# Finer-grained loads of the sorted expert rows (per-part semaphores), a three-deep SiLU buffer, and fewer ScalarE waits in the expert phase

A Trainium2 kernel in raw Bass, reviewed for correctness before it was run.

## The reference

~~~python
import numpy as np
import jax
import jax.numpy as jnp
def _softmax(x, axis=-1):
    return jax.nn.softmax(x, axis=axis)
def _gelu(x):
    return jax.nn.gelu(x, approximate=True)
def _silu(x):
    return jax.nn.silu(x)
def _sigmoid(x):
    return jax.nn.sigmoid(x)
def _layernorm(x, axis=-1, eps=1e-05):
    m = jnp.mean(x, axis=axis, keepdims=True)
    v = jnp.var(x, axis=axis, keepdims=True)
    return (x - m) / jnp.sqrt(v + eps)
def _scatter_add(tgt, idx, src, axis=0):
    return tgt.at[idx].add(src)
def _segment_sum(src, seg, n):
    return jax.ops.segment_sum(src, seg, n)
kernel_name = 'mk_sandwich_d1_jaxref_r8_e8cfbd'
def setup_inputs(seed: int=0):
    np.random.seed(seed)
    _w = jnp.asarray
    def _L0_attn_setup():
        import jax, jax.numpy as jnp
        import numpy as np
        NUM_HEADS = 16
        key = jax.random.key(seed)
        ks = jax.random.split(key, 11)
        B, S, D = (4, 128, 128)
        M = 128
        hd = D // NUM_HEADS
        s = 0.02
        return {'x': jax.random.normal(ks[0], (B, S, D), jnp.float32), 'Wq': jax.random.normal(ks[1], (D, D), jnp.float32) * s, 'bq': jax.random.normal(ks[2], (D,), jnp.float32) * s, 'Wk': jax.random.normal(ks[3], (D, D), jnp.float32) * s, 'bk': jax.random.normal(ks[4], (D,), jnp.float32) * s, 'Wv': jax.random.normal(ks[5], (D, D), jnp.float32) * s, 'bv': jax.random.normal(ks[6], (D,), jnp.float32) * s, 'Wo': jax.random.normal(ks[7], (D, D), jnp.float32) * s, 'bo': jax.random.normal(ks[8], (D,), jnp.float32) * s, 'rel_k': jax.random.normal(ks[9], (2 * M + 1, hd), jnp.float32), 'rel_v': jax.random.normal(ks[10], (2 * M + 1, hd), jnp.float32)}
    _L0_attn_in = _L0_attn_setup()
    def _L0_ffn_setup():
        import jax, jax.numpy as jnp
        import numpy as np
        E = 16
        H = 128
        F = 256
        TOP_K = 1
        B, S = (2, 128)
        key = jax.random.key(seed)
        ks = jax.random.split(key, 7)
        s = 0.02
        return {'hidden_states': jax.random.normal(ks[0], (B, S, H), jnp.float32), 'w_router': jax.random.normal(ks[1], (E, H), jnp.float32) * s, 'gate_up_proj': jax.random.normal(ks[2], (E, H, 2 * F), jnp.float32) * s, 'down_proj': jax.random.normal(ks[3], (E, F, H), jnp.float32) * s, 'w_gate': jax.random.normal(ks[4], (F, H), jnp.float32) * s, 'w_up': jax.random.normal(ks[5], (F, H), jnp.float32) * s, 'w_down': jax.random.normal(ks[6], (H, F), jnp.float32) * s}
    _L0_ffn_in = _L0_ffn_setup()
    _d = {'L0_attn_x': _L0_attn_in['x'], 'L0_attn_Wq': _L0_attn_in['Wq'], 'L0_attn_bq': _L0_attn_in['bq'], 'L0_attn_Wk': _L0_attn_in['Wk'], 'L0_attn_bk': _L0_attn_in['bk'], 'L0_attn_Wv': _L0_attn_in['Wv'], 'L0_attn_bv': _L0_attn_in['bv'], 'L0_attn_Wo': _L0_attn_in['Wo'], 'L0_attn_bo': _L0_attn_in['bo'], 'L0_attn_rel_k': _L0_attn_in['rel_k'], 'L0_attn_rel_v': _L0_attn_in['rel_v'], 'L0_ffn_w_router': _L0_ffn_in['w_router'], 'L0_ffn_gate_up_proj': _L0_ffn_in['gate_up_proj'], 'L0_ffn_down_proj': _L0_ffn_in['down_proj'], 'L0_ffn_w_gate': _L0_ffn_in['w_gate'], 'L0_ffn_w_up': _L0_ffn_in['w_up'], 'L0_ffn_w_down': _L0_ffn_in['w_down']}
    _x0 = _d['L0_attn_x']
    _d['L0_attn_x'] = jax.random.normal(jax.random.fold_in(jax.random.key(seed), 1), (16, 512, 128), dtype=_x0.dtype)
    del _x0
    return _d
def reference(L0_attn_x, L0_attn_Wq, L0_attn_bq, L0_attn_Wk, L0_attn_bk, L0_attn_Wv, L0_attn_bv, L0_attn_Wo, L0_attn_bo, L0_attn_rel_k, L0_attn_rel_v, L0_ffn_w_router, L0_ffn_gate_up_proj, L0_ffn_down_proj, L0_ffn_w_gate, L0_ffn_w_up, L0_ffn_w_down):
    def _L0_attn_ref(x, Wq, bq, Wk, bk, Wv, bv, Wo, bo, rel_k, rel_v):
        import jax, jax.numpy as jnp
        import numpy as np
        NUM_HEADS = 16
        B, S, D = x.shape
        H = NUM_HEADS
        hd = D // H
        M = (rel_k.shape[0] - 1) // 2
        def proj(W, b):
            return (x @ W.T + b).reshape(B, S, H, hd).transpose(0, 2, 1, 3)
        q = proj(Wq, bq)
        k = proj(Wk, bk)
        v = proj(Wv, bv)
        r = jnp.arange(S)
        idx = jnp.clip(r[None, :] - r[:, None], -M, M) + M
        rpk = rel_k[idx]
        rpv = rel_v[idx]
        content = jnp.einsum('bhqd,bhkd->bhqk', q, k)
        relative = jnp.einsum('bhqd,qkd->bhqk', q, rpk)
        scores = (content + relative) / jnp.sqrt(jnp.float32(hd))
        w = jax.nn.softmax(scores, axis=-1)
        out = jnp.einsum('bhqk,bhkd->bhqd', w, v) + jnp.einsum('bhqk,qkd->bhqd', w, rpv)
        out = out.transpose(0, 2, 1, 3).reshape(B, S, D)
        return out @ Wo.T + bo
    def _L0_ffn_ref(hidden_states, w_router, gate_up_proj, down_proj, w_gate, w_up, w_down):
        import jax, jax.numpy as jnp
        import numpy as np
        E = 16
        H = 128
        F = 256
        TOP_K = 1
        B, S = (2, 128)
        b, s, h = hidden_states.shape
        x = hidden_states.reshape(-1, h)
        logits = x @ w_router.T
        _, top_idx = jax.lax.top_k(logits, TOP_K)
        mask = jax.nn.one_hot(top_idx, E, dtype=logits.dtype).sum(axis=1)
        scores = jax.nn.sigmoid(logits) * mask
        masked_inputs = scores.T[:, :, None] * x[None, :, :]
        gate_up = jnp.einsum('eth,ehf->etf', masked_inputs, gate_up_proj)
        gate, up = jnp.split(gate_up, 2, axis=-1)
        expert_out = jnp.einsum('etf,efh->eth', up * jax.nn.silu(gate), down_proj)
        shared = jax.nn.silu(x @ w_gate.T) * (x @ w_up.T) @ w_down.T
        out = shared + expert_out.sum(axis=0)
        return out.reshape(b, s, h)
    x = L0_attn_x
    x = x + _layernorm(_L0_attn_ref(_layernorm(x, axis=-1), L0_attn_Wq, L0_attn_bq, L0_attn_Wk, L0_attn_bk, L0_attn_Wv, L0_attn_bv, L0_attn_Wo, L0_attn_bo, L0_attn_rel_k, L0_attn_rel_v), axis=-1)
    x = x + _layernorm(_L0_ffn_ref(_layernorm(x, axis=-1), L0_ffn_w_router, L0_ffn_gate_up_proj, L0_ffn_down_proj, L0_ffn_w_gate, L0_ffn_w_up, L0_ffn_w_down), axis=-1)
    return x
_drawn_inputs = setup_inputs
def setup_inputs(seed=0):
    import zlib
    import numpy as np
    out = dict(_drawn_inputs(seed))
    spreads = {}
    factors = {'L0_attn_bq': 3.688, 'L0_attn_Wk': 4.338, 'L0_attn_bk': 8.0}
    for name, (base, spread) in spreads.items():
        noise = np.random.default_rng([zlib.crc32(name.encode()), seed]).standard_normal(out[name].shape)
        drawn = base * np.exp(spread * noise) if base else spread * noise
        out[name] = jnp.asarray(drawn.astype(out[name].dtype))
    for name, factor in factors.items():
        out[name] = (out[name] * factor).astype(out[name].dtype)
    return out
~~~

## The kernel before

This version passed the check below.

Parts that the change does not touch are left out, as marked.

~~~python
from contextlib import ExitStack
import math
import concourse.bass as bass
import numpy as np
from concourse import mybir
F32 = mybir.dt.float32
F16 = mybir.dt.float16
I32 = mybir.dt.int32
U32 = mybir.dt.uint32
ACT = mybir.ActivationFunctionType
ALU = mybir.AluOpType
AX = mybir.AxisListType
B, S, D = 16, 512, 128
H, HD = 16, 8
M = 128
NP = B // 2
P = 128
NT = S // P
E, F = 16, 256
TOK = B * S
TILES = TOK // P
UNITS = 2 * NP
SORTED = TILES + E
EPS = 1e-5
NU, NS, NB = 4, 4, 8
TERMS = ((0, 0), (0, 1), (1, 0))
ROWS_TERM = 3 * HD
ROWS_HEAD = ROWS_TERM + 2
ROWS_REL = NU * ROWS_TERM
ROWS_CON = 4 * ROWS_HEAD
NE8 = 8
SLOTS = 2 * NT * NT * NS
MAXSCALE = 2.0 ** -14
XMAX = 12.0
TWICE_MAXROW = float(np.array([-1.0 / MAXSCALE] * 2, np.float16).view(np.float32)[0])
# ... lines 36 to 38 left out
RUN = 4
GROUP_Q = NE8 * RUN
GROUPS_T = P // GROUP_Q
BEYOND_R = GROUP_Q - RUN + M
BEYOND_L = 1 - M
EDGE = S - BEYOND_R
PLAIN_AT, LEFT_AT, KN_W = EDGE, EDGE + S, 2 * EDGE + S
def near_keys(k):
# ... lines 47 to 49 left out
    return q0 + BEYOND_L, S, PLAIN_AT + q0 + BEYOND_L
def query_of(four):
    return GROUP_Q * (four % GROUPS_T) + RUN * (four // GROUPS_T)
Z_W, Z_0 = 384, 255
WHOLE_ARRAY = (slice(0, P),)
COLUMN_TILES = tuple(slice(32 * c, 32 * c + 32) for c in range(4))
def attention(nc, out, x, Wq, bq, Wk, bk, Wv, bv, Wo, bo, rel_k, rel_v, w_router, gate_up, down, w_gate, w_up, w_down):
    ctx = ExitStack()
    outer = ExitStack()
    def dram(name, shape, dt):
        return nc.dram_tensor(name, shape, dt, kind="Internal").ap()
# ... lines 61 to 71 left out
    with outer:
        def osb(name, shape, dt):
            return outer.enter_context(nc.sbuf_tensor(name, shape, dt))
# ... lines 75 to 80 left out
        WE = osb("WE", [P, E, 2 * F + 2 * D], F32)
        c15 = osb("c15", [P, NT], F32)
        power = osb("power", [P, NT], F32)
        moe_sem = {n: outer.enter_context(nc.semaphore(n)) for n in MOE_SEMS.split()}
# ... lines 85 to 100 left out
def attention_phase(nc, ctx, a):
# ... lines 102 to 107 left out
    def sb(name, shape, dt=F32):
        return ctx.enter_context(nc.sbuf_tensor(name, shape, dt))
    def pb(name, shape, dt=F32):
        return ctx.enter_context(nc.psum_tensor(name, shape, dt))
    def sem(name):
        return ctx.enter_context(nc.semaphore(name))
    def part_of_shared(start, *shape):
        n = math.prod(shape)
        assert start + n <= shared_part.shape[1]
# ... lines 117 to 131 left out
    KC = [part16[0:ROWS_CON, 2048 * j:2048 * j + 2048].rearrange("p (b g v k) -> p b g v k", b=2, g=4, v=2) for j in range(NT)]
    QC = [part16[0:ROWS_CON, 8192 + 4096 * r:12288 + 4096 * r].rearrange("p (b g h q) -> p b g h q", b=2, g=4, h=4) for r in range(2)]
    QT = [part16[0:ROWS_REL, 16384 + 4096 * r:20480 + 4096 * r].rearrange("p (b h q) -> p b h q", b=2, h=H) for r in range(2)]
    VC = [shared_part[:, 12288 + 576 * j:12864 + 576 * j].rearrange("p (b v h n) -> p b v h n", b=2, v=2, h=H) for j in range(NT)]
# ... lines 136 to 159 left out
    qm = ks[:].rearrange("p a t v k -> p (a t v k)")
    zrow = sb("zrow", [P, ROW])
    number_i = sb("number_i", [P, NT], I32)
    number = sb("number", [P, NT])
# ... lines 164 to 174 left out
    x2T = sb("x2T", [P, S])
    xs = sb("xs", [P, NT, ROW])
    lg = sb("lg", [P, NT, E])
    lmax = sb("lmax", [P, NT])
# ... lines 179 to 199 left out
    sg = sb("sg", [P, NT])
    w_flat = [buf[:].rearrange("p a b c d -> p (a b c d)") for buf in w]
    unit_x = [w_flat[0][:, S * r:S * r + S] for r in range(4)]
    unit_act = [w_flat[r][:, 4 * S:6 * S].rearrange("p (c n) -> p c n", c=2) for r in range(2)]
    unit_h = [w_flat[1][:, 2 * S * r:2 * S * (r + 1)].rearrange("p (c n) -> p c n", c=2) for r in range(2)]
    unit_y = [w_flat[r % 2][:, S * (6 + r // 2):S * (7 + r // 2)].rearrange("p (t d) -> p t d", t=NT) for r in range(4)]
    sc = [pb(f"sc{r}", [P, S]) for r in range(2)]
    mix = [pb(f"mix{r}", [P, S]) for r in range(2)]
    pv = [pb(f"pv{r}", [P, S]) for r in range(2)]
    rel = [pb(f"rel{r}", [P, S]) for r in range(2)]
    we = [part_of_shared(768 * r, 2 * F + 2 * D) for r in range(RING)]
    srow = [part_of_shared(5376 + 1024 * r, GROUP, D) for r in range(2)]
    x1g = [part_of_shared(7424 + 1032 * r, GROUP, D + 1) for r in range(2)]
    ysh = [part_of_shared(9488 + 1024 * r, GROUP, D) for r in range(2)]
    yg = [part_of_shared(11536 + 1024 * r, GROUP, D) for r in range(2)]
    og = [part_of_shared(13584 + 1024 * r, GROUP, D) for r in range(2)] + [w_flat[1][:, 0:GROUP * D].rearrange("p (k d) -> p k d", k=GROUP)]
    hT = [part_of_shared(15632 + 256 * r, 2, P) for r in range(4)]
    act_s = [part_of_shared(16656 + 256 * r, 2, P) for r in range(2)]
    sT = [part_of_shared(17168 + 128 * r, P) for r in range(2)] + [w_flat[0][:, P * r:P * r + P] for r in range(2)]
    eid_p = sb("eid_p", [P, 1])
    eid_e = sb("eid_e", [P, E])
    diag = sb("diag", [P, P])
    eid = sb("eid", [1, SORTED], I32)
    pad_i = sb("pad_i", [P, GROUP], I32)
    pad = sb("pad", [P, GROUP])
    st3 = [sb(f"st3{r}", [P, GROUP, 6]) for r in range(2)]
    mv3 = [sb(f"mv3{r}", [P, GROUP, 2]) for r in range(2)]
    var3, rstd3 = ([sb(f"{n}{r}", [P, GROUP]) for r in range(2)] for n in ("var3_", "rstd3_"))
    rtmp3 = sb("rtmp3", [P, GROUP])
    oidx_f = [sb(f"oidx_f{r}", [P, GROUP]) for r in range(OUT_RING)]
    oidx = [sb(f"oidx{r}", [P, GROUP], U32) for r in range(OUT_RING)]
    gu = [full[:].rearrange("p (c n) -> p c n", c=4) for full in (*sc, rel[1])]
    tr = [mix[r][:, 0:P] for r in range(2)]
    y_p = [pv[0][:, 0:D], pv[1][:, 0:D], rel[0][:, 0:D]]
    m = a["moe_sem"]
    xs_ld, x1_ld, ysh_ld = ([m[f"{n}{r}"] for r in range(2)] for n in ("xs_ld", "x1_ld", "ysh_ld"))
    out_st = [m[f"out_st{r}"] for r in range(OUT_RING)]
    names = ("w_ld w_ld2 w_ld3 tab act_zero bnd_ps rk_ps qb_dve wn_ld pool_set dve_set act_set pe_set sp_set wt_ld rv_ld zeroed kc_zeroed "
             "x_ld0 x_ld1 xn_step xn_done xT_ps xnT_rdy q_ps q_ev k_ps k_read k_ev v_ps v_ev qsplit ksplit "
             "qs_st qn_st qm_step qm_rdy qm_st ks_st vs_st qb_done qn_ld0 qn_ld1 nat_ps mx_done ms_step ms_done ms_st "
             "qc_ld0 qc_ld1 kc_ld0 kc_ld1 kc_ld2 kc_ld3 s_done exp_done pv_done pv_ev rel_ev o_st "
             "o_ld o_step O_rdy op_ps ln_step x1_done xn2_done x2T_ps x2T_ev lg_ps lg_read lg_ev "
             "dve_passed pool_passed sp_passed root root2 top_step sg_done number_step sg_step xs_done oh_rdy cnt_ps cnt_read al_step spot_rdy z_st "
             "x2T_st unit_ld0 unit_ld1 unit_ld2 unit_ld3 unit_gu unit_tick unit_silu unit_hid unit_dn unit_out unit_st0 unit_st1 unit_st2 unit_st3")
    s = {n: sem(n) for n in names.split()}
    x_ld = [s["x_ld0"], s["x_ld1"]]
    qn_ld = [s["qn_ld0"], s["qn_ld1"]]
    qc_ld = [s["qc_ld0"], s["qc_ld1"]]
    kc_ld = [s[f"kc_ld{j}"] for j in range(NT)]
    unit_ld = [s[f"unit_ld{r}"] for r in range(4)]
    unit_st = [s[f"unit_st{r}"] for r in range(4)]
# ... lines 251 to 254 left out
    def at_least(eng, name, value):
        if not (isinstance(value, int) and value <= 0):
            eng.wait_ge(s[name] if isinstance(name, str) else name, value)
    def turns(eng, body):
        for i in range(NP):
            body(i, i > 0, i < NP - 1, i < NP - 2)
    def slots_together(slot, nxt):
        return 4 if nxt and abs(slot // 32 - slot // 8 % 4) <= 1 else 2
    shared = []
    for slot in range(SLOTS):
        shared.append(("row max", slot))
        for half in range(2):
            if slot - 64 * half in PREPARE_PE:
# ... lines 268 to 280 left out
    def wait_for_bank(pe, job, i, prev, nxt, nxt2):
        n, turns_back = place[job] - 2, 0
        while True:
            if n < 0:
                if isinstance(i, int) and i == 0:
                    return
                n, turns_back = n + len(shared), 1
                nxt, nxt2 = True, nxt
                prev = not isinstance(i, int) or i > 1
            what, turn = shared[n], i - turns_back
            if what[0] == "row max" and nxt:
                pe.wait_ge(s["mx_done"], 128 * (turn + 1) + what[1] + 1)
                return
# ... lines 294 to 322 left out
    LOADS, MORE_LOADS, LATE_LOADS = 2 + 4 + 1, 2 + 1 + 2, 6 + 1 + 1
# ... lines 324 to 329 left out
    def _(sp):
# ... lines 331 to 334 left out
        with nc.allow_non_contiguous_dma(reason="small tables, once"):
# ... lines 336 to 340 left out
            for n, r in ((1, 0), (2, 2 * M)):
                src = rel_k[r:r + 1, :]
                sp.dma_start(bkr[:, n:n + 1], bass.AP(src.tensor, src.offset, [[0, H], [1, HD], [1, 1]])).then_inc(ld, 16)
            sp.dma_start(rk_rows, rel_k[0:2 * M].rearrange("(a p) d -> p a d", p=P)).then_inc(ld, 16)
            ld = s["w_ld2"]
# ... lines 346 to 348 left out
            for n, r in ((0, 0), (1, 2 * M)):
                src = rel_v[r:r + 1, :]
                sp.dma_start(vedge[:, n, :], bass.AP(src.tensor, src.offset, [[0, P], [1, HD]])).then_inc(ld, 16)
            load_x(0, 1)
            ld = s["w_ld3"]
# ... lines 354 to 390 left out
        def load_qn(n, b2, half):
# ... lines 392 to 397 left out
            for e in range(NE8):
                row = HD * e
                sp.dma_start(Qn[half][row:row + HD, e, :, :], src[e, :, :, 32 * half:32 * half + 32]).then_inc(qn_ld[half], 16)
        def store_kv(n, b2):
            c = 2 * n + b2
# ... lines 403 to 436 left out
        def load_kv(n, j):
# ... lines 438 to 446 left out
            for hh in range(4):
                row = ROWS_HEAD * hh
                sp.dma_start(KC[j][row:row + ROWS_TERM].rearrange("r b g v k -> r (b g) (v k)"), src[hh, :, :, j, :]).then_inc(kc_ld[j], 16)
            sp.dma_start(VC[j][:].rearrange("p b v h n -> p b (v h n)"),
                         vs_d[bass.ds(2 * n, 2), :, j, :].rearrange("b p n -> p b n")).then_inc(kc_ld[j], 16)
        def store_o(n, t):
# ... lines 453 to 459 left out
            for q32 in range(NS):
                for u in range(NU):
                    row = 32 * q32 + HD * (NU - 1 - u)
                    q0 = P * t + 32 * u + NB * q32
                    sp.dma_start(dst[:, :, q0:q0 + NB], rel_s[row:row + HD, u, :, :]).then_inc(s["o_st"], 16)
        def load_o(n, half):
            c = 2 * n + half
# ... lines 467 to 479 left out
        def load_experts():
# ... lines 481 to 484 left out
            sp.wait_ge(s["xn_done"], B)
            sp.dma_start(WE[:, :, 0:2 * F], gate_up.rearrange("e h f -> h e f")).then_inc(we_ld, 16)
            for c in range(2):
                sp.dma_start(WE[:, :, 2 * F + D * c:2 * F + D * c + D], down[:, P * c:P * c + P, :].rearrange("e f d -> f e d")).then_inc(we_ld, 16)
        def store_x2T(n, half):
            c = 2 * n + half
# ... lines 491 to 498 left out
        def turn(i, prev, nxt, nxt2):
            for slot in range(SLOTS):
# ... lines 501 to 540 left out
                if slot == LOAD_O[0]:
                    load_o(i, 0)
                if prev and slot == LOAD_O[1]:
                    load_o(i - 1, 1)
                if slot == 126:
                    store_x2T(i, 0)
                if prev and slot == 72:
                    store_x2T(i - 1, 1)
                if i < 2 and slot in ZERO_AT[i]:
                    zero_sorted((xs_d, ysh_d)[i], ZERO_AT[i].index(slot))
                if not nxt and slot == 45:
                    load_experts()
        sp.wait_ge(s["dve_set"], RPART_READY)
# ... lines 554 to 585 left out
        store_q(1, 0)
        store_max(0, 1, 2)
        store_kv(1, 0)
        store_max(0, 1, 3)
        turns(sp, turn)
        for u in range(4):
            load_unit(u)
        store_o(NP - 1, NT - 1)
        load_o(NP - 1, 1)
        for u in range(4, 11):
            load_unit(u)
        store_x2T(NP - 1, 1)
        for u in range(11, UNITS):
            load_unit(u)
        sp.wait_ge(s["z_st"], 2 * ZERO_STORES)
        def expert_rows(src, g, c0, c1):
            return src[P * GROUP * g:P * GROUP * (g + 1), c0:c1].rearrange("(k p) n -> p k n", p=P)
        def load_rows(g):
            at_least(sp, m["sT_ps"], GROUP * (g - 1))
            sp.dma_start(srow[g % 2], expert_rows(xs_d, g, 0, D)).then_inc(xs_ld[g % 2], 16)
        def load_ysh(g):
            if g == 2:
                sp.wait_ge(m["sum0"], 1)
            at_least(sp, m["y_ev"], GROUP * (g - 1))
            sp.dma_start(ysh[g % 2], expert_rows(ysh_d, g, 0, D)).then_inc(ysh_ld[g % 2], 16)
        def load_x1(g):
            if g >= 2:
                sp.wait_ge(m["out_rdy"], 2 * FINISHED[g - 2])
            sp.dma_start(x1g[g % 2], expert_rows(xs_d, g, D, ROW)).then_inc(x1_ld[g % 2], 16)
        sp.wait_ge(s["s_done"], SLOTS * NP)
        sp.wait_ge(s["pv_done"], SLOTS * NP)
        sp.wait_ge(scat, 64 * 2 * NP)
        for g in range(3):
            load_rows(g)
        for r in range(4):
            sp.wait_ge(unit_st[r], 16 * NT * (UNITS // 4))
        for g in range(2):
            load_ysh(g)
        for g in range(2):
            load_x1(g)
        for g in range(2, GROUPS):
            load_ysh(g)
            if g + 1 < GROUPS:
                load_rows(g + 1)
            if g > 2:
                load_x1(g - 1)
        load_x1(GROUPS - 1)
    @block.tensor
    def _(pe):
        def transpose(out_, in_):
            k = in_.shape[0]
            return nc.tensor.transpose(out_, in_, ident[0:k, 0:k])
        def prep(n, b2, step, mix):
            c = 2 * n + b2
            if step == 0:
                pe.wait_ge(s["xn_done"], c + 1)
                for t in range(NT):
                    mm = transpose(mix[:, P * t:P * t + P], xn[:, t, :])
                mm.then_inc(s["xT_ps"], 1)
            elif step == 1:
                pe.wait_ge(s["xnT_rdy"], c + 1)
                nc.tensor.matmul(mix[:], wqT[:], xnT[:], start=True, stop=True).then_inc(s["q_ps"], 1)
# ... lines 648 to 685 left out
        def natural(n, b2, k, nat, tiled):
            c = 2 * n + b2
            if k == 0:
                pe.wait_ge(s["k_ev"], c + 1)
            if n == 0 and b2 == 0 and k == 0:
                pe.wait_ge(s["qb_dve"], 1)
            if k % 32 == 0:
# ... lines 693 to 776 left out
        def turn(i, prev, nxt, nxt2):
            for slot in range(SLOTS):
                scores(i, slot)
                if nxt:
                    wait_for_bank(pe, ("row max", slot), i, prev, nxt, nxt2)
                    natural(i + 1, slot // 64, slot % 64, bank("row max", slot), abs(slot // 32 - slot // 8 % 4) > 1)
                for half in range(2):
# ... lines 784 to 860 left out
        finish(NP - 1, 1, 1, mix[0])
        downs(6)
        finish(NP - 1, 1, 2, mix[0])
        downs(7)
        finish(NP - 1, 1, 3, mix[0])
        gates_and_ups(8)
        for u in range(9, UNITS - 1):
            gates_and_ups(u)
            downs(u - 1)
        pe.wait_ge(s["cnt_read"], 2 * NP)
        pe.wait_ge(m["cnt_step"], 3)
        nc.tensor.matmul(mix[1][:, 0:P], ones[:], diag[:], start=True, stop=True).then_inc(m["cnt_ps2"], 1)
        gates_and_ups(UNITS - 1)
        def transpose_rows(n):
            g, k = n // GROUP, n % GROUP
            if k == 0:
                pe.wait_ge(xs_ld[g % 2], 16 * (g // 2 + 1))
            if n == 0:
                pe.wait_ge(m["eid_rdy"], 1)
            at_least(pe, m["sT_ev"], n - 1)
            nc.tensor.transpose(tr[n % 2], srow[g % 2][:, k, :], ident[:]).then_inc(m["sT_ps"], 1)
        for n in range(2):
            transpose_rows(n)
        downs(UNITS - 2)
        downs(UNITS - 1)
        def expert_gates(n):
            pe.wait_ge(m["sT_ev"], n + 1)
            pe.wait_ge(m["we_done"], n + 1)
            if n == 0:
                pe.wait_ge(s["unit_hid"], 2 * UNITS)
            if n == 2:
                pe.wait_ge(s["unit_out"], UNITS)
            at_least(pe, m["h_done"], n - 2)
            for c in range(4):
                mm = nc.tensor.matmul(gu[n % 3][:, c, :], we[n % RING][:, P * c:P * c + P], sT[n % 4], start=True, stop=True)
            mm.then_inc(m["gu_ps"], 1)
        def expert_downs(n):
            pe.wait_ge(m["h_done"], n + 1)
            at_least(pe, m["y_ev"], n - 2)
            for c in range(2):
                mm = nc.tensor.matmul(y_p[n % 3], hT[n % 4][:, c, :], we[n % RING][:, 2 * F + D * c:2 * F + D * c + D], start=(c == 0), stop=(c == 1))
            mm.then_inc(m["y_ps"], 1)
        for n in range(SORTED):
# ... lines 904 to 911 left out
    def _(act):
# ... lines 913 to 992 left out
        def turn(i, prev, nxt, nxt2):
            for slot in range(SLOTS):
# ... lines 995 to 1008 left out
                for earlier in due:
                    head = earlier % 32 - BY_HEAD[earlier // 32]
                    if 0 <= head < H:
                        ahead = earlier // 32 + 1
                        if ahead < 4 and nxt:
                            by_head(i + 1, ahead // 2, ahead % 2, (head,))
                        if ahead == 4 and nxt2:
                            by_head(i + 2, 0, 0, (head,))
                for half in range(2):
                    if (prev or half == 0) and slot - FINISH[half] in finish_at[half]:
                        finish(i - half, half, finish_at[half][slot - FINISH[half]], bank("finish", half, 1))
        prep(0, 0, 1, mix[0])
# ... lines 1021 to 1038 left out
        def silu(u):
            for c in range(2):
                act.wait_ge(s["unit_gu"], 2 * u + c + 1)
                at_least(act, "unit_hid", 2 * u + c - 3)
                nc.scalar.activation(unit_act[u % 2][:, c, :], sc[c][:], ACT.Silu).then_inc(s["unit_silu"], 1)
        def copy_y(u):
            act.wait_ge(s["unit_dn"], u + 1)
# ... lines 1046 to 1052 left out
        finish(NP - 1, 1, 0, mix[0])
        copy_y(6)
        finish(NP - 1, 1, 1, mix[0])
        copy_y(7)
        silu(8)
        for u in range(9, UNITS - 1):
            silu(u)
            copy_y(u - 1)
        silu(UNITS - 1)
        def expert_weights(n):
            at_least(act, m["y_ps"], n - RING + 1)
            e = act.value_load(eid[0:1, n:n + 1], min_val=0, max_val=E - 1)
            nc.scalar.copy(we[n % RING], WE[:, bass.ds(e, 1), :].rearrange("p o n -> p (o n)")).then_inc(m["we_done"], 1)
        def copy_rows(n):
            act.wait_ge(m["sT_ps"], n + 1)
            at_least(act, m["gu_ps"], n - 3)
            nc.scalar.copy(sT[n % 4], tr[n % 2]).then_inc(m["sT_ev"], 1)
        def expert_silu(n):
            act.wait_ge(m["gu_ps"], n + 1)
            at_least(act, m["h_done"], n - 1)
            nc.scalar.activation(act_s[n % 2], gu[n % 3][:, 0:2, :], ACT.Silu).then_inc(m["silu_done"], 1)
        act.wait_ge(m["we_ld"], 48)
        act.wait_ge(m["eid_rdy"], 1)
        for n in range(2):
            copy_rows(n)
        copy_y(UNITS - 2)
        for n in range(AHEAD):
            expert_weights(n)
        copy_y(UNITS - 1)
        for n in range(SORTED):
            if n < SORTED - 2:
                copy_rows(n + 2)
            expert_silu(n)
            if n + AHEAD < SORTED:
                expert_weights(n + AHEAD)
    @block.vector
    def _(dve):
# ... lines 1090 to 1096 left out
        link(nc.vector.memset(Wn[64:P].bitcast(F32), 0.0))
        def moments(src, stats, mean_var, half, rs, base, step, part):
            if part == 0:
                for t in range(NT):
                    ins = nc.vector.bn_stats(stats[:, t, :], src[:, t, :])
                ins.then_inc(s[step], 1)
                return
# ... lines 1104 to 1109 left out
            nc.vector.tensor_scalar(half[:], mean_var[:, :, 1], EPS, None, ALU.add).then_inc(s[step], 1)
        def normalize(dst, src, mean_var, rs, root, roots, tiles=range(NT)):
            if tiles[0] == 0:
                dve.wait_ge(s[root], roots + 1 + (LAST_ROOT_STEPS - 1) * max(0, roots + 1 - (4 * NP - 2)) * (root == "root2"))
            for t in tiles:
                ins = nc.vector.tensor_scalar(dst[:, t, :], src[:, t, :], mean_var[:, t, 0:1], rs[:, t:t + 1], ALU.subtract, ALU.mult)
            return ins
        def prep(n, b2, step, mix=None):
# ... lines 1118 to 1125 left out
            else:
                dve.wait_ge(s["v_ps"], c + 1)
                at_least(dve, "vs_st", 16 * c)
                src = mix[:].rearrange("p (t h d) -> p t h d", t=NT, h=H)
                for v, tiles, far in ((0, slice(0, NT), 0), (1, slice(0, 2), 1), (2, slice(2, NT), 1)):
                    nt = tiles.stop - tiles.start
                    bias = vb[:, v:v + 1, :].rearrange("p o (h d) -> p o h d", d=HD).broadcast_to([P, nt, H, HD])
                    ins = nc.vector.tensor_tensor(vst[:, tiles, far, :, 0:HD], src[:, tiles], bias, ALU.add)
# ... lines 1134 to 1445 left out
        def expert_ids():
            dve.wait_ge(s["al_step"], PLACE_STEPS * (2 * NP))
            nc.vector.scalar_tensor_tensor(out=eid_e[:], in0=iota_e[:], scalar=float(E), in1=owner[:], op0=ALU.add, op1=ALU.mult).then_inc(m["cnt_step"], 1)
            dve.wait_ge(m["cnt_step"], 1)
            nc.vector.tensor_reduce(eid_p[:], eid_e[:], AX.X, ALU.add).then_inc(m["cnt_step"], 1)
            dve.wait_ge(m["cnt_step"], 2)
            nc.vector.tensor_scalar(diag[:], ident[:], eid_p[:, 0:1], None, ALU.mult).then_inc(m["cnt_step"], 1)
            dve.wait_ge(m["iotas"], 1)
            nc.vector.tensor_copy(pad[:], pad_i[:]).then_inc(m["cnt_step"], 1)
        def expert_ids_read():
            dve.wait_ge(m["cnt_step"], 4)
            dve.wait_ge(m["cnt_ps2"], 1)
            nc.vector.tensor_copy(eid[:], mix[1][0:1, 0:SORTED]).then_inc(m["eid_rdy"], 1)
        for u in range(8, UNITS):
            hidden(u)
            for part in range(1, PLACE_STEPS + 1):
                if (part - 1) // 9 == u - 8:
                    place_tokens(last, 1, part, None)
            if u == 11:
                expert_ids()
            if u == 14:
                expert_ids_read()
        def expert_hidden(n):
            dve.wait_ge(m["silu_done"], n + 1)
            at_least(dve, m["y_ps"], n - 3)
            nc.vector.tensor_tensor(hT[n % 4], act_s[n % 2], gu[n % 3][:, 2:4, :], ALU.mult).then_inc(m["h_done"], 1)
        def add_shared(n):
            g, k = n // GROUP, n % GROUP
            dve.wait_ge(m["y_ps"], n + 1)
            if g == 0:
                nc.vector.tensor_copy(yg[0][:, k, :], y_p[n % 3]).then_inc(m["y_ev"], 1)
                return
            if k == 0:
                dve.wait_ge(ysh_ld[g % 2], 16 * (g // 2 + 1))
                at_least(dve, m["fin_step"], 4 * (g - 2) + 1)
            nc.vector.tensor_tensor(yg[g % 2][:, k, :], y_p[n % 3], ysh[g % 2][:, k, :], ALU.add).then_inc(m["y_ev"], 1)
        def add_first_shared():
            dve.wait_ge(m["y_ev"], GROUP)
            dve.wait_ge(ysh_ld[0], 16)
            nc.vector.tensor_tensor(yg[0], yg[0], ysh[0], ALU.add).then_inc(m["sum0"], 1)
        def first_moments(part):
            dve.wait_ge(m["sum0"], 1)
            for k in range(4 * part, 4 * part + 4):
                nc.vector.bn_stats(st3[0][:, k, :], yg[0][:, k, :]).then_inc(m["st0_step"], 1)
        def first_means(part):
            dve.wait_ge(m["st0_step"], 4 * part + 4)
            for k in range(4 * part, 4 * part + 4):
                nc.vector.bn_aggr(mv3[0][:, k, :], st3[0][:, k, :]).then_inc(m["mv0_step"], 1)
        def expert_moments(n):
            g, k = n // GROUP, n % GROUP
            dve.wait_ge(m["y_ev"], n + 1)
            nc.vector.bn_stats(st3[g % 2][:, k, :], yg[g % 2][:, k, :]).then_inc(m["st_step"], 1)
        def mean_and_variance(n):
            g, k = n // GROUP, n % GROUP
            dve.wait_ge(m["st_step"], n - GROUP + 1)
            nc.vector.bn_aggr(mv3[g % 2][:, k, :], st3[g % 2][:, k, :]).then_inc(m["mv_step"], 1)
        def refine(f, k):
            g, k0, size = ENDINGS[f]
            tiles = slice(k0, k0 + size)
            half, root, tmp = var3[g % 2][:, tiles], rstd3[g % 2][:, tiles], rtmp3[:, tiles]
            if k == 0:
                if g == 0:
                    dve.wait_ge(m["mv0_step"], GROUP)
                else:
                    dve.wait_ge(m["mv_step"], GROUP * (g - 1) + k0 + size)
                ins = nc.vector.tensor_scalar(half, mv3[g % 2][:, tiles, 1], EPS, 0.5, ALU.add, ALU.mult)
            else:
                dve.wait_ge(m["root3"], REFINE_STEPS * f + k)
                if k == 1:
                    ins = nc.vector.tensor_scalar(root.bitcast(I32), half.bitcast(I32), 1, None, ALU.logical_shift_right)
                elif k == 2:
                    ins = nc.vector.tensor_scalar(root.bitcast(I32), root.bitcast(I32), -1.0, float(0x5F3759DF - (1 << 22) - (1 << 31)), ALU.mult, ALU.add)
                elif k % 3 == 0:
                    ins = nc.vector.tensor_tensor(tmp, root, root, ALU.mult)
                elif k % 3 == 1:
                    ins = nc.vector.tensor_tensor(tmp, tmp, half, ALU.mult)
                else:
                    ins = nc.vector.scalar_tensor_tensor(out=root, in0=tmp, scalar=1.5, in1=root, op0=ALU.subtract, op1=ALU.mult)
            ins.then_inc(m["root3"], 1)
        def places(g):
            num = x1g[g % 2][:, :, D]
            dve.wait_ge(x1_ld[g % 2], 16 * (g // 2 + 1))
            at_least(dve, out_st[g % OUT_RING], 16 * GROUP * (g // OUT_RING))
            nc.vector.scalar_tensor_tensor(out=oidx_f[g % OUT_RING][:], in0=num, scalar=0.0, in1=pad[:], op0=ALU.is_equal, op1=ALU.mult).then_inc(m["oidx_step"], 1)
            dve.wait_ge(m["oidx_step"], 2 * g + 1)
            nc.vector.scalar_tensor_tensor(out=oidx_f[g % OUT_RING][:], in0=num, scalar=1.0, in1=oidx_f[g % OUT_RING][:], op0=ALU.subtract, op1=ALU.max).then_inc(m["oidx_step"], 1)
            dve.wait_ge(m["oidx_step"], 2 * g + 2)
            nc.vector.tensor_copy(oidx[g % OUT_RING][:], oidx_f[g % OUT_RING][:]).then_inc(m["oidx_rdy"], 1)
        def expert_normalize(f, quarter):
            g, k0, size = ENDINGS[f]
            if quarter == 0:
                dve.wait_ge(m["root3"], REFINE_STEPS * (f + 1))
                if k0 == 0:
                    at_least(dve, out_st[g % OUT_RING], 16 * GROUP * (g // OUT_RING))
            for k in range(k0 + size // 4 * quarter, k0 + size // 4 * (quarter + 1)):
                ins = nc.vector.tensor_scalar(og[g % OUT_RING][:, k, :], yg[g % 2][:, k, :], mv3[g % 2][:, k, 0:1], rstd3[g % 2][:, k:k + 1], ALU.subtract, ALU.mult)
            ins.then_inc(m["fin_step"], 1)
        def residual(f, half):
            g, k0, size = ENDINGS[f]
            dve.wait_ge(m["fin_step"], 4 * f + 2 * half + 2)
            tiles = slice(k0 + size // 2 * half, k0 + size // 2 * (half + 1))
            nc.vector.tensor_tensor(og[g % OUT_RING][:, tiles, :], og[g % OUT_RING][:, tiles, :], x1g[g % 2][:, tiles, 0:D], ALU.add).then_inc(m["out_rdy"], 1)
        def ending(f, step, third):
            g, k0, size = ENDINGS[f]
# ... lines 1550 to 1553 left out
            if third == 2:
                if since == -1 and k0 == 0:
                    places(g)
                if since == 2:
# ... lines 1558 to 1562 left out
        for n in range(SORTED + 5 + REFINE_STEPS // 3 + 5):
            for third in range(3):
                for f in range(len(ENDINGS)):
                    ending(f, n, third)
                if third == 0 and n < SORTED:
                    expert_hidden(n)
                if third == 1 and 0 <= n - 3 < SORTED:
                    add_shared(n - 3)
            if n in (GROUP + 4, GROUP + 5):
# ... lines 1572 to 1581 left out
    def _(pool):
# ... lines 1583 to 1612 left out
        def split_rest(n, b2):
# ... lines 1614 to 1640 left out
            src = kf[:].rearrange("p v (t k) -> p t v k", t=NT)
            pool.tensor_copy(ks[:, 0], src).then_inc(s["ksplit"], 1)
            pool.wait_ge(s["ksplit"], 2 * c + 1)
            pool.tensor_tensor(ks[:, 1], src, ks[:, 0], ALU.subtract).then_inc(s["ksplit"], 1)
        def split(n, b2):
            split_high(n, b2)
# ... lines 1647 to 1659 left out
        def scatter(n, half):
# ... lines 1661 to 1665 left out
            for t in range(NT):
# ... lines 1667 to 1669 left out
                elif half == 0:
                    pool.wait_ge(s["unit_tick"], SCATTER_TICK + 2 * (t - 1))
                pool.indirect_dma_start(xs_d, bass.IndirectOffsetOnAxis(ap=spot_u[:, t:t + 1], axis=0), xs[:, t, :], None).then_inc(scat, 16)
        def turn(i, prev, nxt, nxt2):
            if nxt:
# ... lines 1675 to 1715 left out
        def scatter_unit(u):
            pool.wait_ge(s["unit_out"], u + 1)
            pool.wait_ge(s["z_st"], 2 * ZERO_STORES)
            for t in range(NT):
# ... lines 1720 to 1722 left out
                else:
                    pool.wait_ge(m["gu_ps"], tick - TICKS * UNITS)
                pool.indirect_dma_start(ysh_d, bass.IndirectOffsetOnAxis(ap=spots[:, NT * u + t:NT * u + t + 1], axis=0),
                                        unit_y[u % 4][:, t, :], None).then_inc(unit_st[u % 4], 16)
        pool.iota(pad_i[:], [[P, GROUP]], base=NOWHERE, channel_multiplier=1).then_inc(m["iotas"], 1)
        for u in range(11):
            scatter_unit(u)
# ... lines 1730 to 1742 left out
        for f in range(len(ENDINGS)):
            store_rows(f)
        pool.wait_ge(scat, 64 * 2 * NP)
        for r in range(4):
            pool.wait_ge(unit_st[r], 16 * NT * (UNITS // 4))
        for r in range(OUT_RING):
            pool.wait_ge(out_st[r], 16 * GROUP * len(range(r, GROUPS, OUT_RING)))
POOL_SET_DONE = 10
BOUNDS = 8 + 8
SCALED = BOUNDS + 3 + 7
BIASES = SCALED + 3
RPART_READY = BIASES + 8
DVE_SET_DONE = RPART_READY + 3 + 3 + 2
ACT_ZEROES = 4 + 2
ACT_HEADS = 4
ZEROED_FIRST = 5 + E
ZEROED = ZEROED_FIRST + 1
LAST_ROOT_STEPS = 3 + 12
PLACE_STEPS = 27
ROUND = 1.5 * 2.0 ** 30
QN_LOADS = 16 * NE8
QC_LOADS = 16 * 5
RV_PARTS = 6
QM_STORES = 16 * 3
KC_LOADS = 16 * 5
O_STORES = 16 * (8 + 16)
ZERO_TILES = 16
ZERO_AT = ((12, 28, 44, 92, 108), (12, 28, 44, 60, 76))
ZERO_STORES = 16 * (SORTED // ZERO_TILES)
PREPARE_PE = {10: 0, 15: 1, 16: 2, 21: 3}
FINISH_PE = ({15: 0, 38: 1, 39: 2, 42: 3}, {25: 0, 44: 1, 46: 2, 54: 3})
LAST_FINISH_PE = ({20: 0, 38: 1, 39: 2, 42: 3}, FINISH_PE[1])
PROLOGUE_PE = ({4: 0, 12: 1, 18: 2, 30: 3}, {68: 0, 72: 1, 80: 2, 90: 3})
PROLOGUE_DVE = ({2: 2, 33: 3}, {20: 0, 21: 1, 62: 2, 93: 3})
BY_HEAD = (1, 10, 6, 14)
OUTPUTS_AT = (5, 8)
FINISH = (85, 24)
LOAD_O = (79, 16)
SCATTER_AT = (34, 98)
SCATTER_STEP = (4, 2)
FIRST_TILES, LAST_TILES = range(0, NT // 2), range(NT // 2, NT)
MOE_SEMS = ("scat we_ld cnt_ps2 cnt_step eid_rdy iotas xs_ld0 xs_ld1 x1_ld0 x1_ld1 ysh_ld0 ysh_ld1 sT_ps sT_ev we_done gu_ps silu_done "
            "h_done y_ps y_ev sum0 st0_step mv0_step st_step mv_step dve_passed2 pool_passed2 fin_step root3 oidx_step oidx_rdy out_rdy out_st0 out_st1 out_st2")
OUT_RING = 3
RING = 7
GROUP = 8
GROUPS = SORTED // GROUP
ROW = 2 * D + 1
HALF = D
NOWHERE = 1 << 20
AHEAD = 4
TICKS = 4
SCATTER_TICK = 7
STORE_AT = 12
REFINE_STEPS = 3 + 9
WHOLE = GROUPS - 3
ENDINGS = [(g, 0, GROUP) for g in range(WHOLE)] + [(g, k0, GROUP // 2) for g in range(WHOLE, GROUPS) for k0 in (0, GROUP // 2)]
FINISHED = [sum(g <= last for g, _, _ in ENDINGS) for last in range(GROUPS)]
_INS = ["L0_attn_x", "L0_attn_Wq", "L0_attn_bq", "L0_attn_Wk", "L0_attn_bk", "L0_attn_Wv", "L0_attn_bv", "L0_attn_Wo", "L0_attn_bo",
        "L0_attn_rel_k", "L0_attn_rel_v", "L0_ffn_w_router", "L0_ffn_gate_up_proj", "L0_ffn_down_proj",
        "L0_ffn_w_gate", "L0_ffn_w_up", "L0_ffn_w_down"]
_OUTS = [((16, 512, 128), "float32")]
def kernel(**inputs):
# ... lines 1806 to 1811 left out
    for name in _INS:
        a = _np.ascontiguousarray(inputs[name])
        arrays[f"in_{name}_dram"] = a
        args.append(nc.dram_tensor(f"in_{name}_dram", a.shape, _mybir.dt.from_np(a.dtype), kind="ExternalInput").ap())
    outs = []
    for i, (shape, dtype) in enumerate(_OUTS):
        dt = _mybir.dt.from_np(_np.dtype(dtype))
        outs.append(nc.dram_tensor(f"out_{i}_dram", shape, dt, kind="ExternalOutput").ap())
# ... lines 1820 to 1824 left out
~~~

## The change

The expert phase loaded eight-tile groups with one DMA and one semaphore per buffer, so a buffer could be refilled only after all eight tiles were consumed. The change splits the `srow` and `ysh` loads into four two-tile parts and the `x1g` loads into two four-tile parts, each with its own semaphore. `act_s` grows to three buffers, the third placed in unit input space that is free by then. With that ring, ScalarE drops the `h_done` and `gu_ps` waits that other waits already imply.

~~~diff
--- before.py
+++ after.py
@@ -213,9 +213,9 @@
     ysh = [part_of_shared(9488 + 1024 * r, GROUP, D) for r in range(2)]
     yg = [part_of_shared(11536 + 1024 * r, GROUP, D) for r in range(2)]
     og = [part_of_shared(13584 + 1024 * r, GROUP, D) for r in range(2)] + [w_flat[1][:, 0:GROUP * D].rearrange("p (k d) -> p k d", k=GROUP)]
     hT = [part_of_shared(15632 + 256 * r, 2, P) for r in range(4)]
-    act_s = [part_of_shared(16656 + 256 * r, 2, P) for r in range(2)]
+    act_s = [part_of_shared(16656 + 256 * r, 2, P) for r in range(2)] + [w_flat[0][:, 512:768].rearrange("p (c n) -> p c n", c=2)]
     sT = [part_of_shared(17168 + 128 * r, P) for r in range(2)] + [w_flat[0][:, P * r:P * r + P] for r in range(2)]
     eid_p = sb("eid_p", [P, 1])
     eid_e = sb("eid_e", [P, E])
     diag = sb("diag", [P, P])
@@ -231,9 +231,10 @@
     gu = [full[:].rearrange("p (c n) -> p c n", c=4) for full in (*sc, rel[1])]
     tr = [mix[r][:, 0:P] for r in range(2)]
     y_p = [pv[0][:, 0:D], pv[1][:, 0:D], rel[0][:, 0:D]]
     m = a["moe_sem"]
-    xs_ld, x1_ld, ysh_ld = ([m[f"{n}{r}"] for r in range(2)] for n in ("xs_ld", "x1_ld", "ysh_ld"))
+    xs_ld, ysh_ld = ([[m[f"{n}{r}_{part}"] for part in range(PARTS)] for r in range(2)] for n in ("xs_ld", "ysh_ld"))
+    x1_ld = [[m[f"x1_ld{r}_{part}"] for part in range(2)] for r in range(2)]
     out_st = [m[f"out_st{r}"] for r in range(OUT_RING)]
     names = ("w_ld w_ld2 w_ld3 tab act_zero bnd_ps rk_ps qb_dve wn_ld pool_set dve_set act_set pe_set sp_set wt_ld rv_ld zeroed kc_zeroed "
              "x_ld0 x_ld1 xn_step xn_done xT_ps xnT_rdy q_ps q_ev k_ps k_read k_ev v_ps v_ev qsplit ksplit "
              "qs_st qn_st qm_step qm_rdy qm_st ks_st vs_st qb_done qn_ld0 qn_ld1 nat_ps mx_done ms_step ms_done ms_st "
@@ -597,40 +598,53 @@
         store_x2T(NP - 1, 1)
         for u in range(11, UNITS):
             load_unit(u)
         sp.wait_ge(s["z_st"], 2 * ZERO_STORES)
-        def expert_rows(src, g, c0, c1):
-            return src[P * GROUP * g:P * GROUP * (g + 1), c0:c1].rearrange("(k p) n -> p k n", p=P)
-        def load_rows(g):
-            at_least(sp, m["sT_ps"], GROUP * (g - 1))
-            sp.dma_start(srow[g % 2], expert_rows(xs_d, g, 0, D)).then_inc(xs_ld[g % 2], 16)
-        def load_ysh(g):
+        def expert_rows(src, g, part, parts, c0, c1):
+            tiles = GROUP // parts
+            row = P * (GROUP * g + tiles * part)
+            return src[row:row + P * tiles, c0:c1].rearrange("(k p) n -> p k n", p=P)
+        def load_rows(g, part):
+            two = slice(2 * part, 2 * part + 2)
+            at_least(sp, m["sT_ps"], GROUP * (g - 2) + 2 * part + 2 if g >= 2 else 0)
+            sp.dma_start(srow[g % 2][:, two, :], expert_rows(xs_d, g, part, PARTS, 0, D)).then_inc(xs_ld[g % 2][part], 16)
+        def load_ysh(g, part):
             if g == 2:
                 sp.wait_ge(m["sum0"], 1)
-            at_least(sp, m["y_ev"], GROUP * (g - 1))
-            sp.dma_start(ysh[g % 2], expert_rows(ysh_d, g, 0, D)).then_inc(ysh_ld[g % 2], 16)
-        def load_x1(g):
+            two = slice(2 * part, 2 * part + 2)
+            at_least(sp, m["y_ev"], GROUP * (g - 2) + 2 * part + 2 if g >= 2 else 0)
+            sp.dma_start(ysh[g % 2][:, two, :], expert_rows(ysh_d, g, part, PARTS, 0, D)).then_inc(ysh_ld[g % 2][part], 16)
+        def load_x1(g, part):
             if g >= 2:
                 sp.wait_ge(m["out_rdy"], 2 * FINISHED[g - 2])
-            sp.dma_start(x1g[g % 2], expert_rows(xs_d, g, D, ROW)).then_inc(x1_ld[g % 2], 16)
+            four = slice(4 * part, 4 * part + 4)
+            sp.dma_start(x1g[g % 2][:, four, :], expert_rows(xs_d, g, part, 2, D, ROW)).then_inc(x1_ld[g % 2][part], 16)
         sp.wait_ge(s["s_done"], SLOTS * NP)
         sp.wait_ge(s["pv_done"], SLOTS * NP)
         sp.wait_ge(scat, 64 * 2 * NP)
-        for g in range(3):
-            load_rows(g)
+        for g in range(2):
+            for part in range(PARTS):
+                load_rows(g, part)
         for r in range(4):
             sp.wait_ge(unit_st[r], 16 * NT * (UNITS // 4))
         for g in range(2):
-            load_ysh(g)
+            for part in range(PARTS):
+                load_ysh(g, part)
         for g in range(2):
-            load_x1(g)
+            for part in range(2):
+                load_x1(g, part)
+        for part in range(PARTS):
+            load_rows(2, part)
         for g in range(2, GROUPS):
-            load_ysh(g)
-            if g + 1 < GROUPS:
-                load_rows(g + 1)
-            if g > 2:
-                load_x1(g - 1)
-        load_x1(GROUPS - 1)
+            for part in range(PARTS):
+                if g >= 4 and part < 2:
+                    load_x1(g - 2, part)
+                load_ysh(g, part)
+                if g + 1 < GROUPS:
+                    load_rows(g + 1, part)
+        for g in range(GROUPS - 2, GROUPS):
+            for part in range(2):
+                load_x1(g, part)
     @block.tensor
     def _(pe):
         def transpose(out_, in_):
             k = in_.shape[0]
@@ -872,10 +886,10 @@
         nc.tensor.matmul(mix[1][:, 0:P], ones[:], diag[:], start=True, stop=True).then_inc(m["cnt_ps2"], 1)
         gates_and_ups(UNITS - 1)
         def transpose_rows(n):
             g, k = n // GROUP, n % GROUP
-            if k == 0:
-                pe.wait_ge(xs_ld[g % 2], 16 * (g // 2 + 1))
+            if k % 2 == 0:
+                pe.wait_ge(xs_ld[g % 2][k // 2], 16 * (g // 2 + 1))
             if n == 0:
                 pe.wait_ge(m["eid_rdy"], 1)
             at_least(pe, m["sT_ev"], n - 1)
             nc.tensor.transpose(tr[n % 2], srow[g % 2][:, k, :], ident[:]).then_inc(m["sT_ps"], 1)
@@ -1064,14 +1078,12 @@
             e = act.value_load(eid[0:1, n:n + 1], min_val=0, max_val=E - 1)
             nc.scalar.copy(we[n % RING], WE[:, bass.ds(e, 1), :].rearrange("p o n -> p (o n)")).then_inc(m["we_done"], 1)
         def copy_rows(n):
             act.wait_ge(m["sT_ps"], n + 1)
-            at_least(act, m["gu_ps"], n - 3)
             nc.scalar.copy(sT[n % 4], tr[n % 2]).then_inc(m["sT_ev"], 1)
         def expert_silu(n):
             act.wait_ge(m["gu_ps"], n + 1)
-            at_least(act, m["h_done"], n - 1)
-            nc.scalar.activation(act_s[n % 2], gu[n % 3][:, 0:2, :], ACT.Silu).then_inc(m["silu_done"], 1)
+            nc.scalar.activation(act_s[n % 3], gu[n % 3][:, 0:2, :], ACT.Silu).then_inc(m["silu_done"], 1)
         act.wait_ge(m["we_ld"], 48)
         act.wait_ge(m["eid_rdy"], 1)
         for n in range(2):
             copy_rows(n)
@@ -1467,22 +1479,24 @@
                 expert_ids_read()
         def expert_hidden(n):
             dve.wait_ge(m["silu_done"], n + 1)
             at_least(dve, m["y_ps"], n - 3)
-            nc.vector.tensor_tensor(hT[n % 4], act_s[n % 2], gu[n % 3][:, 2:4, :], ALU.mult).then_inc(m["h_done"], 1)
+            nc.vector.tensor_tensor(hT[n % 4], act_s[n % 3], gu[n % 3][:, 2:4, :], ALU.mult).then_inc(m["h_done"], 1)
         def add_shared(n):
             g, k = n // GROUP, n % GROUP
             dve.wait_ge(m["y_ps"], n + 1)
             if g == 0:
                 nc.vector.tensor_copy(yg[0][:, k, :], y_p[n % 3]).then_inc(m["y_ev"], 1)
                 return
+            if k % 2 == 0:
+                dve.wait_ge(ysh_ld[g % 2][k // 2], 16 * (g // 2 + 1))
             if k == 0:
-                dve.wait_ge(ysh_ld[g % 2], 16 * (g // 2 + 1))
                 at_least(dve, m["fin_step"], 4 * (g - 2) + 1)
             nc.vector.tensor_tensor(yg[g % 2][:, k, :], y_p[n % 3], ysh[g % 2][:, k, :], ALU.add).then_inc(m["y_ev"], 1)
         def add_first_shared():
             dve.wait_ge(m["y_ev"], GROUP)
-            dve.wait_ge(ysh_ld[0], 16)
+            for part in range(PARTS):
+                dve.wait_ge(ysh_ld[0][part], 16)
             nc.vector.tensor_tensor(yg[0], yg[0], ysh[0], ALU.add).then_inc(m["sum0"], 1)
         def first_moments(part):
             dve.wait_ge(m["sum0"], 1)
             for k in range(4 * part, 4 * part + 4):
@@ -1523,9 +1537,10 @@
                     ins = nc.vector.scalar_tensor_tensor(out=root, in0=tmp, scalar=1.5, in1=root, op0=ALU.subtract, op1=ALU.mult)
             ins.then_inc(m["root3"], 1)
         def places(g):
             num = x1g[g % 2][:, :, D]
-            dve.wait_ge(x1_ld[g % 2], 16 * (g // 2 + 1))
+            for part in range(2):
+                dve.wait_ge(x1_ld[g % 2][part], 16 * (g // 2 + 1))
             at_least(dve, out_st[g % OUT_RING], 16 * GROUP * (g // OUT_RING))
             nc.vector.scalar_tensor_tensor(out=oidx_f[g % OUT_RING][:], in0=num, scalar=0.0, in1=pad[:], op0=ALU.is_equal, op1=ALU.mult).then_inc(m["oidx_step"], 1)
             dve.wait_ge(m["oidx_step"], 2 * g + 1)
             nc.vector.scalar_tensor_tensor(out=oidx_f[g % OUT_RING][:], in0=num, scalar=1.0, in1=oidx_f[g % OUT_RING][:], op0=ALU.subtract, op1=ALU.max).then_inc(m["oidx_step"], 1)
@@ -1780,11 +1795,14 @@
 LOAD_O = (79, 16)
 SCATTER_AT = (34, 98)
 SCATTER_STEP = (4, 2)
 FIRST_TILES, LAST_TILES = range(0, NT // 2), range(NT // 2, NT)
-MOE_SEMS = ("scat we_ld cnt_ps2 cnt_step eid_rdy iotas xs_ld0 xs_ld1 x1_ld0 x1_ld1 ysh_ld0 ysh_ld1 sT_ps sT_ev we_done gu_ps silu_done "
+MOE_SEMS = ("scat we_ld cnt_ps2 cnt_step eid_rdy iotas sT_ps sT_ev we_done gu_ps silu_done "
             "h_done y_ps y_ev sum0 st0_step mv0_step st_step mv_step dve_passed2 pool_passed2 fin_step root3 oidx_step oidx_rdy out_rdy out_st0 out_st1 out_st2")
 OUT_RING = 3
+PARTS = 4
+MOE_SEMS += "".join(f" {n}{r}_{part}" for n in ("xs_ld", "ysh_ld") for r in range(2) for part in range(PARTS))
+MOE_SEMS += "".join(f" x1_ld{r}_{part}" for r in range(2) for part in range(2))
 RING = 7
 GROUP = 8
 GROUPS = SORTED // GROUP
 ROW = 2 * D + 1
~~~

## The check

The check is the build for the chip, then a run in the instruction-level simulator with its race detector on. The run must end, and the outputs must be finite and agree with the reference within bounds. The ways it can end:

A. it passes
B. a data race: two accesses to the same memory (SBUF, PSUM or DRAM) that nothing orders, a PSUM bank conflict among them
C. a semaphore race: a wait that different increments can meet, or an increment or clear that is not ordered with a wait and can change what the wait sees
D. deadlock or hang: instructions wait on each other for ever, whether the build finds the cycle, the simulator stops, or the run times out
E. NaN or inf turns up in an output or on the way
F. wrong values: finite, but they differ from the reference by more than the check allows
G. a read of memory that was never written or still holds another tile's data, or an access out of bounds
H. the build refuses the kernel: no space, an operand or instruction that the hardware rules do not allow, or a check of the builder such as low-precision accumulation
I. the chip stops the program with an error

## The review, before the run

Sizes: `SORTED` = 80, `GROUP` = 8, `GROUPS` = 10, `PARTS` = 4.

**`act_s`, three deep.** `expert_silu(n)` overwrites what `expert_hidden(n-3)` read, so it needs `h_done >= n-2`. ScalarE no longer waits on that directly. It waits `gu_ps >= n+1`, and the `expert_gates(n)` that raises it follows `at_least(pe, m["h_done"], n - 2)`. The order holds exactly, with no slack. `silu(n)` may now overlap `hidden(n-2)` and `hidden(n-1)`. They read `gu[n%3]`, `gu[(n-2)%3]` and `gu[(n-1)%3]`, which are three separate PSUM tensors, so no bank collides.

**Overlay of `act_s[2]`.** `w_flat[0][:, 512:768]` lies in `unit_x[1]`, last used by unit 13. The late `sT` buffers take columns 0:256, `unit_act[0]` takes 2048:3072, and `unit_y` starts at 3072. The first write is `expert_silu(2)`, after `gu_ps >= 3`. PE raises that after `gates_and_ups(13)` in program order, and PE had waited for that unit's load. Safe.

**`copy_rows` without its `gu_ps` wait.** `sT[n%4]` was last read by `expert_gates(n-4)`, which needs `gu_ps >= n-3`. `copy_rows(n)` runs in trip n-2, after `expert_silu(n-3)` waited `gu_ps >= n-2`. Safe.

**`srow` parts.** Part p of group g overwrites tiles 2p and 2p+1 of group g-2. The last of these is n = 8(g-2)+2p+1, which raises `sT_ps` to 8(g-2)+2p+2, the value waited for. PE waits at each even k on `xs_ld[g % 2][k // 2]`, value `16 * (g // 2 + 1)`. Each semaphore has only one load outstanding, since the next is issued after PE consumed the previous one.

**`ysh` parts.** The count has the same form on `y_ev`. Group 0 only copies and does not read `ysh`, but `load_ysh(2, …)` also waits `sum0`, and `add_first_shared` waits all four parts. Safe.

**`x1g` halves.** `places(g)` waits both halves before reading column D of all eight tiles, and `residual` follows on the same engine. Refill still waits `out_rdy` at `2 * FINISHED[g - 2]`. Groups 0–1, then 2–7 in the loop, then 8–9: each is loaded once.

**Shapes.** The row start `P * (GROUP * g + tiles * part)` with two or four tiles matches `[P, 2, D]` and `[P, 4, D+1]`.

**SP order, the least trusted place.** SP is one queue, so a late wait holds up everything behind it.
- `load_x1(G, 1)` now sits behind `load_ysh(G+2, 0)` (`y_ev >= 8G+2`) and, for G ≤ 6, `load_rows(G+3, 0)` (`sT_ps >= 8G+10`). VectorE blocks in `places(G)` only after step 8G+11, judged from the loop's tail length. By then `hidden(8G+11)` has passed, so PE has transposed past tile 8G+9.
- For G = 7 there is no further row load. `y_ev >= 58` is met at step 60, before `places(7)`.
- For G = 8, `load_ysh(9, 3)` needs `y_ev >= 64`, met at step 66, before `places(8)`.
- `load_rows(2, …)` moved behind the `unit_st` waits, and the last unit scatters on GpSimd wait for `gu_ps`. A cycle would need those scatters to want about 15 expert gates, because transposes appear to run two tiles ahead and groups 0–1 hold 16. Before the change, VectorE already could not pass `add_shared(8)` until `ysh` arrived, capping `gu_ps` near 14. Four ticks per unit suggests a need near 8. The tick expression is not shown, so this remains an estimate.

**Semaphores.** The two visible lists grow from 138 to 152. The Trainium skill overview gives 256 per core. Some may be reserved.

**Numerics.** Same operations on the same data in the same order per tile.

Chances: A 87, B 3, C 2, D 4, E 0.5, F 1, G 1, H 1, I 0.5.

Forecast: A

## The result

The version passed the check. It also gave the right result on a Trainium2 chip.

## Why

The version passed the build, the simulator with its race detector, and a run on a Trainium2 chip. The reasons below come from reading the code. No run with a part left out is shown.

**`act_s` without ScalarE's `h_done` wait.** `expert_silu(n)` writes `act_s[n % 3]`, last read by `expert_hidden(n-3)`, which raises `h_done` to n-2. ScalarE now waits only on `act.wait_ge(m["gu_ps"], n + 1)`. That value comes from `expert_gates(n)`, which first runs `at_least(pe, m["h_done"], n - 2)`. The order passes through PE, and the count of that wait has no slack. With two buffers the old reader would be `expert_hidden(n-2)`, which needs `h_done` at n-1. Had the wait been dropped with `act_s[n % 2]` kept, no printed wait would have ordered the two: a data race, unless the order of PE's main loop, which is left out, supplied it (not run).

**`sT` without the `gu_ps` wait.** `sT[n % 4]` was last read by `expert_gates(n-4)`, so `gu_ps` must be n-3. `copy_rows(n)` stands in trip n-2, after `expert_silu(n-3)` waited for n-2, which leaves one to spare.

**The overlay.** `w_flat[0][:, 512:768]` clears the late `sT` buffers (0:256), `unit_act[0]` (2048:3072) and `unit_y` (from 3072). It lies in `unit_x[1]`. Its first write follows `gu_ps` 3, and PE issues that work after `gates_and_ups(UNITS - 1)`. A start at column 0 or 128 would have hit `sT`.

**`srow` parts.** Part p of group g replaces tiles 2p and 2p+1 of group g-2. The second of them raises `sT_ps` to `GROUP * (g - 2) + 2 * part + 2`, which is the value waited for. One less would release the load before the second tile was transposed. PE waits at each even k, on that part's own semaphore.

**One semaphore per part.** The Trainium skill's DMA page says that two DMAs in flight on one semaphore can fill each other's count. Four parts on one `xs_ld[g % 2]` would have invited that. Here a part's next load is issued only after its consumer has waited for the previous one.

**`ysh[0]`.** Group 0 raises `y_ev` by copying, without reading `ysh`. `add_first_shared` reads `ysh[0]` later, so `y_ev` alone would let group 2 overwrite it. `if g == 2:` with `sp.wait_ge(m["sum0"], 1)` still guards every part.

**`x1g` halves.** `places` reads column D of all eight tiles and waits for both halves. A wait on half 0 only would have let it read half 1 early. The calls cover groups 0–1, then 2–7 through `load_x1(g - 2, part)`, then 8–9, each half once.

**SP's queue.** `load_x1(G, 1)` stands behind `load_ysh(G+2, 0)`, which needs `y_ev` 8G+2, and for G ≤ 6 behind `load_rows(G+3, 0)`, which needs `sT_ps` 8G+10. In the other direction, `load_x1(G, 0)` waits for `out_rdy` ahead of `load_ysh(G+2, 0)`. That order was already there before the change, and the second half waits for the same value, so it adds nothing.

**Not settled by reading.** The exact step of `places`, the tick at which the last unit scatters wait for `gu_ps`, and the order of PE's work inside its main loop lie in lines left out. The finished runs show that no cycle exists there, not how much slack remains. Whether the finer loads save time is not shown.

## On a chip

The chip run also gave the right result, though a right result does not show that every timing is covered. The waits in the code, one semaphore per part in flight, say that DMA parts that land in another order or at other times are still covered.

## The review in hindsight

The forecast was right. The deciding step was tracing the removed `h_done` wait through PE: `gu_ps` at n+1 already implies `h_done` at n-2, exactly what a three-deep `act_s` needs. The part counts for `srow` and `ysh`, and the `sum0` guard, were worked out with numbers and hold.

There is one real gap in the SP section. It studied what `load_x1(G, 1)` sits behind, but not what `load_x1(G, 0)` holds up while it waits for `out_rdy`, namely `load_ysh(G+2, 0)` and the row loads after it. The old loop already put `load_x1(2)` ahead of `load_ysh(4)`, so comparing the two loops would have closed this in one line.

"PE had waited for that unit's load" was stated flatly, although the body of `gates_and_ups` is left out. The estimate for the scatter ticks was marked as such, fairly.

## What to carry to other kernels

When a wait is removed because another implies it, write the chain with numbers: which value the last reader raises, who waits for it, and which later value the writer waits for; then check it against the buffer count. When a load is split into parts, give each part in flight its own semaphore, as the Trainium skill's DMA page advises, and recount each refill wait against the last read of that part, which may come after the tile's own count is raised, as with `ysh[0]` here. Then walk the issuing queue in both directions: what each new load stands behind, and what it holds up.
